# A change to a kernel

A Trainium2 kernel in Tile for eight cores. Each change is traced through the code before it is run; then its result is given, and at the end why.

## The inputs

From the reference program:

~~~python
kernel_name = 'mk_flamingo_gated_d2_seqx_r4_e2530a'
~~~

The reference program's inputs, by name, type and shape, before any split over the cores:

~~~text
x: bfloat16 [8, 112, 256]
ctx_1024: bfloat16 [8, 375, 256]
g_xattn: bfloat16 [2]
g_ffn: bfloat16 [2]
L0_xattn_Wq: bfloat16 [256, 256]
L0_xattn_Wkv: bfloat16 [256, 512]
L0_xattn_Wp: bfloat16 [256, 256]
L0_xattn_bp: bfloat16 [256]
L0_xattn_ln_g: bfloat16 [16]
L0_xattn_ln_b: bfloat16 [16]
L0_ffn_weight: bfloat16 [256, 256]
L0_ffn_aux_weight1: bfloat16 [256, 256]
L0_ffn_aux_weight2: bfloat16 [256, 256]
L0_ffn_bias: bfloat16 [256]
L1_xattn_Wq1: bfloat16 [256, 512]
L1_xattn_Wk1: bfloat16 [256, 512]
L1_xattn_Wv1: bfloat16 [256, 512]
L1_xattn_Wk2: bfloat16 [256, 512]
L1_xattn_Wv2: bfloat16 [256, 512]
L1_xattn_Wo: bfloat16 [512, 256]
L1_xattn_bo: bfloat16 [256]
L1_ffn_gate_w: bfloat16 [8, 256]
L1_ffn_gate_up_proj: bfloat16 [8, 2048, 256]
L1_ffn_down_proj: bfloat16 [8, 256, 1024]
~~~

## The kernel

This version passes the check below.

~~~python
import concourse.bass as bass
from concourse import mybir
BF = mybir.dt.bfloat16
F16 = mybir.dt.float16
F32 = mybir.dt.float32
A = mybir.ActivationFunctionType
OP = mybir.AluOpType
X = mybir.AxisListType.X
GROUP = [list(range(8))]
EPS = 1e-5
ALL = ("core_a", "core_b", "hbm")
T, C = 112, 375
PARTS = ((0, 160), (160, 96))
CAP = 384
CHUNKS = ((0, 1), (0, 1), (0, 2), (0, 2), (1, 3), (1, 3), (2, 3), (2, 3))
LIMITS = (128, 256, 384, 256, 128)
def input_shard_spec():
    return {
        "x": (ALL, None, None),
        "ctx_1024": (ALL, None, None),
        "L1_ffn_gate_up_proj": (ALL, None, None),
        "L1_ffn_down_proj": (ALL, None, None),
    }
def kernel(tc, ins, outs):
    nc = tc.nc
    out = outs[0]
    with (
        tc.sbuf_pool(name="w", bufs=1) as wp,
        tc.sbuf_pool(name="sb", bufs=1) as sp,
        tc.sbuf_pool(name="rot", bufs=3) as rp,
        tc.psum_pool(name="ps", bufs=1) as pp,
    ):
        n_ps = [0]
        wide = tc.psum_pool(name="wide", bufs=1)
        s_pool = [(wide.__enter__(), 2)]
        def psum(tag, shape, dt=F32):
            n_ps[0] += 1
            pool = s_pool[0][0] if tag == "s" else pp
            bufs = {"s": s_pool[0][1], "st": 3}.get(tag, 1)
            return pool.tile(shape, dt, tag=tag, name=f"{tag}{n_ps[0]}", bufs=bufs)
        def sb(name, shape, dt=BF):
            return sp.tile(shape, dt, name=name, tag=name)
        def load(t, src):
            nc.sync.dma_start(out=t, in_=src)
        def rows(key):
            return ins[key].rearrange("(k p) n -> p k n", p=128)
        def wload(key, n):
            t = wp.tile([128, ins[key].shape[0] // 128, n], BF, name=key + "_t", tag=key)
            load(t[:], rows(key))
            return t
        def row(ap):
            return ap.rearrange("(o n) -> o n", o=1)
        ctx_t = sb("ctx_t", [125, 3, 256])
        load(ctx_t[:], ins["ctx_1024"][0].rearrange("(c p) f -> p c f", p=125))
        wk0 = wp.tile([128, 2, 256], BF, name="wk0", tag="wk0")
        load(wk0[:], rows("L0_xattn_Wkv")[:, :, 0:256])
        wq = wload("L0_xattn_Wq", 256)
        x_t = sb("x_t", [T, 256])
        load(x_t[:], ins["x"][0])
        fa1 = wload("L0_ffn_aux_weight1", 256)
        fw = wload("L0_ffn_weight", 256)
        fa2 = wload("L0_ffn_aux_weight2", 256)
        grow = sb("grow", [1, 2, 16])
        load(grow[:, 0, :], row(ins["L0_xattn_ln_g"]))
        load(grow[:, 1, :], row(ins["L0_xattn_ln_b"]))
        wv0 = wp.tile([128, 2, 256], BF, name="wv0", tag="wv0")
        load(wv0[:], rows("L0_xattn_Wkv")[:, :, 256:512])
        gates = sb("gates", [1, 4])
        load(gates[:, 0:2], row(ins["g_xattn"]))
        load(gates[:, 2:4], row(ins["g_ffn"]))
        bias = sb("bias", [1, 3, 256])
        load(bias[:, 0, :], row(ins["L0_xattn_bp"]))
        load(bias[:, 1, :], row(ins["L1_xattn_bo"]))
        load(bias[:, 2, :], row(ins["L0_ffn_bias"]))
        wpj = wload("L0_xattn_Wp", 256)
        wk2 = wload("L1_xattn_Wk2", 512)
        wv2 = wload("L1_xattn_Wv2", 512)
        wq1 = wload("L1_xattn_Wq1", 512)
        wk1 = wload("L1_xattn_Wk1", 512)
        wv1 = wload("L1_xattn_Wv1", 512)
        gun = wp.tile([128, 16, 256], BF, name="gun", tag="gun")
        for z in range(2):
            load(
                gun[:, 8 * z : 8 * z + 8, :],
                ins["L1_ffn_gate_up_proj"][0, 1024 * z : 1024 * (z + 1), :].rearrange("(i p) h -> p i h", p=128),
            )
        wo = wload("L1_xattn_Wo", 256)
        dnn = wp.tile([128, 2, 1024], BF, name="dnn", tag="dnn")
        load(dnn[:], ins["L1_ffn_down_proj"][0].rearrange("(k p) i -> p k i", p=128))
        gw = sb("gw", [8, 256])
        load(gw[:], ins["L1_ffn_gate_w"][:, :])
        order = tc.manual_schedule(
            engines={mybir.EngineType.PE, mybir.EngineType.Activation, mybir.EngineType.DVE}
        )
        order.__enter__()
        pool_order = tc.manual_schedule(engines={mybir.EngineType.Pool})
        pool_order.__enter__()
        ident = sb("ident", [128, 128])
        nc.gpsimd.memset(ident[:], 0.0)
        nc.gpsimd.affine_select(
            out=ident[:], in_=ident[:], compare_op=OP.not_equal, fill=1.0, base=0,
            pattern=[[-1, 128]], channel_multiplier=1,
        )
        nc.scalar.preload_act_table_set("natural_log_exp_and_others")
        identh = sb("identh", [128, 128], F16)
        epsc = sb("epsc", [128, 1], F32)
        nc.vector.memset(epsc[:], EPS)
        mhalf = sb("mhalf", [128, 1], F32)
        nc.vector.memset(mhalf[:], -0.5)
        ones = sb("ones", [128, 128])
        nc.vector.memset(ones[:], 1.0)
        p_dve = nc.vector.partition_id()
        own = bass.ds(p_dve, 1)
        q_nat = sb("q_nat", [T, 16, 32], F16)
        nc.vector.memset(q_nat[:], 0.0)
        k_nat = sb("k_nat", [125, 3, 16, 32], F16)
        nc.vector.memset(k_nat[:], 0.0)
        nc.vector.memset(k_nat[:, :, :, 16:17], 0.25)
        nc.gpsimd.tensor_copy(identh[:], ident[:])
        gro = sb("gro", [1, 2, 4, 32])
        nc.gpsimd.memset(gro[:], 0.0)
        nc.gpsimd.memset(gro[:, 0, :, 16:17], 1.0)
        cen = sb("cen", [128, 2, 256])
        nc.gpsimd.memset(cen[:], -1.0 / 256)
        for k in range(2):
            nc.gpsimd.affine_select(
                out=cen[:, k, :], in_=cen[:, k, :], compare_op=OP.not_equal, fill=1.0 - 1.0 / 256, base=128 * k,
                pattern=[[-1, 256]], channel_multiplier=1,
            )
        def warm_pe(n, tag="o"):
            p = psum(tag, [128, 4, 128])
            for _ in range(n):
                nc.tensor.matmul(p[:], ident[:], ident[:].unsqueeze(1).broadcast_to([128, 4, 128]), start=True, stop=True)
        def ln_stats(src, name, on_act=False):
            st = rp.tile([T, 6], F32, tag="ln_st", name=name + "_st")
            nc.vector.bn_stats(st[:], src)
            mv = rp.tile([T, 2], F32, tag="ln_mv", name=name + "_mv")
            nc.vector.bn_aggr(mv[:], st[:])
            rs = rp.tile([T, 1], F32, tag="ln_rs", name=name + "_rs")
            ve = rp.tile([T, 1], F32, tag="ln_ve", name=name + "_ve")
            if on_act:
                nc.scalar.activation(ve[:], mv[:, 1:2], A.Ln, bias=epsc[0:T, :])
                nc.scalar.activation(rs[:], ve[:], A.Exp, scale=-0.5)
            else:
                nc.vector.tensor_scalar_add(ve[:], mv[:, 1:2], EPS)
                nc.gpsimd.tensor_tensor(rs[:], ve[:], mhalf[0:T, :], op=OP.pow)
            return mv, rs
        def transpose2(dst, src, dt, idt, tag="st"):
            p = psum(tag, [128, 2, T], dt)
            for k in range(2):
                nc.tensor.transpose(p[:, k, :], src[:, k * 128 : (k + 1) * 128], idt[0:T, 0:T])
            nc.vector.tensor_copy(dst, p[:])
        def centre(key, src, mu, eng0, eng1):
            mb = sb("mb" + key, [128, 2, 16], F16)
            eng0.tensor_scalar(mb[:], mu[:], 1.0 / 16, None, op0=OP.mult)
            wc = sb("wc" + key, [128, 2, 16, 16], F16)
            for k, eng in enumerate((eng0, eng1)):
                eng.tensor_tensor(
                    wc[:, k], src[:, k, :].rearrange("p (h d) -> p h d", d=16),
                    mb[:, k, :].unsqueeze(2).broadcast_to([128, 16, 16]), op=OP.subtract,
                )
            return wc
        def sumsq(src_ps, np_, nch, name):
            sq = sb(name + "_sq", [np_, nch, 256], F32)
            nc.scalar.activation(sq[:], src_ps, A.Square)
            ss = sb(name + "_ss", [np_, nch * 16], F32)
            nc.vector.reduce_sum(ss[:], sq[:].rearrange("p c (h d) -> p (c h) d", d=16), axis=X)
            return ss
        def rstd(ss, np_, nch, name):
            ve = sb(name + "_ve", [np_, nch * 16], F32)
            nc.scalar.activation(ve[:], ss[:], A.Ln, bias=epsc[0:np_, :], scale=1.0 / 16)
            rs = sb(name + "_rs", [np_, nch * 16], F32)
            nc.scalar.activation(rs[:], ve[:], A.Exp, scale=-0.5)
            return rs
        def head_scale(dst, src_ps, rs, np_, nch):
            for c in range(nch):
                nc.vector.tensor_tensor(
                    dst[:, c], src_ps[:, c, :].rearrange("p (h d) -> p h d", d=16),
                    rs[:, c * 16 : (c + 1) * 16].unsqueeze(2).broadcast_to([np_, 16, 16]), op=OP.mult,
                )
        wcT = sb("wcT", [128, 2, 256])
        wa1T = sb("wa1T", [128, 2, 256])
        w012 = sb("w012", [128, 2, 256])
        def fold(step, eng, tag="s"):
            lhs, rhs, dst = ((fw, cen, wcT), (fa1, wcT, wa1T), (wa1T, fa2, w012))[step]
            p = psum(tag, [128, 2, 256])
            for m in range(2):
                for k in range(2):
                    nc.tensor.matmul(
                        p[:, m, :], lhs[:, k, m * 128 : (m + 1) * 128], rhs[:, k, :], start=(k == 0), stop=(k == 1)
                    )
            eng(dst[:], p[:])
        warm_pe(2)
        ctxT = sb("ctxT", [128, 2, C])
        for k in range(2):
            pt = psum("st", [128, 3, 128], BF)
            for c in range(3):
                nc.tensor.transpose(pt[:, c, 0:125], ctx_t[:, c, k * 128 : (k + 1) * 128], ident[0:125, 0:125])
            nc.scalar.copy(ctxT[:, k, :].rearrange("p (c f) -> p c f", c=3), pt[:, :, 0:125])
        warm_pe(2)
        muk = sb("muk", [128, 2, 16], F32)
        nc.vector.reduce_sum(muk[:], wk0[:].rearrange("p k (h d) -> p k h d", d=16), axis=X)
        wkc = centre("k", wk0, muk, nc.vector, nc.gpsimd)
        for z in range(2):
            nc.gpsimd.tensor_copy(gro[:, z, :, 0:16], grow[:, z, :].unsqueeze(1).broadcast_to([1, 4, 16]))
        mvx, rsx = ln_stats(x_t[:], "lnx", True)
        v0 = sb("v0", [125, 3, 16, 17], F16)
        nc.gpsimd.memset(v0[:, :, :, 16:17], 1.0)
        kpa = psum("s", [125, 2, 256])
        kpq = psum("s", [125, 2, 512])
        kpb, qp = kpq[:, 0:1, 0:256], kpq[0:T, 1:2, 0:256]
        for c in range(3):
            for k in range(2):
                nc.tensor.matmul(
                    kpa[:, c, :] if c < 2 else kpb[:, 0, :], ctxT[:, k, c * 125 : (c + 1) * 125],
                    wkc[:, k].rearrange("p h d -> p (h d)"), start=(k == 0), stop=(k == 1),
                )
        muq = sb("muq", [128, 2, 16], F32)
        nc.vector.reduce_sum(muq[:], wq[:].rearrange("p k (h d) -> p k h d", d=16), axis=X)
        xn = sb("xn", [T, 256], F16)
        nc.vector.tensor_scalar(xn[:], x_t[:], mvx[:, 0:1], rsx[:], op0=OP.subtract, op1=OP.mult)
        wqc = centre("q", wq, muq, nc.vector, nc.gpsimd)
        warm_pe(2)
        xnT = sb("xnT", [128, 2, T], F16)
        p = psum("st", [128, 2, T], F16)
        for k in range(2):
            nc.tensor.transpose(p[:, k, :], xn[:, k * 128 : (k + 1) * 128], identh[0:T, 0:T])
        ssa = sumsq(kpa[:], 125, 2, "ka")
        nc.scalar.copy(xnT[:], p[:])
        ssb = sumsq(kpb, 125, 1, "kb")
        fold(0, nc.scalar.copy, "o")
        for k in range(2):
            nc.tensor.matmul(
                qp[:, 0, :], xnT[:, k, :], wqc[:, k].rearrange("p h d -> p (h d)"), start=(k == 0), stop=(k == 1)
            )
        gp = psum("st", [128, 2])
        for z in range(2):
            nc.tensor.matmul(
                gp[:, z : z + 1], gro[:, z].rearrange("p a b -> p (a b)"), ones[0:1, 0:1], start=True, stop=True
            )
        gbk = sb("gbk", [128, 2], F32)
        nc.vector.tensor_copy(gbk[:], gp[:])
        gbq = sb("gbq", [128, 2], F32)
        nc.vector.tensor_scalar_mul(gbq[:], gbk[:], 4.0)
        rsa = rstd(ssa, 125, 2, "ka")
        vpa = psum("o", [125, 2, 256])
        vpb = psum("st", [125, 256])
        for c in range(3):
            for k in range(2):
                nc.tensor.matmul(
                    vpa[:, c, :] if c < 2 else vpb[:], ctxT[:, k, c * 125 : (c + 1) * 125],
                    wv0[:, k, :], start=(k == 0), stop=(k == 1),
                )
        head_scale(k_nat[:, 0:1, :, 0:16], kpa[:, 0:1, :], rsa, 125, 1)
        pf1 = []
        fold(1, lambda d, p: pf1.append((d, p)), "st")
        ssq = sumsq(qp, T, 1, "q")
        rsb = rstd(ssb, 125, 1, "kb")
        head_scale(k_nat[:, 1:2, :, 0:16], kpa[:, 1:2, :], rsa[:, 16:32], 125, 1)
        rsq = rstd(ssq, T, 1, "q")
        head_scale(k_nat[:, 2:3, :, 0:16], kpb, rsb, 125, 1)
        head_scale(q_nat[:, :, 0:16].unsqueeze(1), qp, rsq, T, 1)
        P0 = [sb(f"P0_{j}", [125, 3, 128], F16) for j in range(8)]
        P1 = [sb(f"P1_{j}", [125, 4, 128], F16) for j in range(8)]
        for t in P0 + P1:
            nc.gpsimd.memset(t[:, :, T:128], 0.0)
        identf = sb("identf", [T, T], F32)
        nc.gpsimd.tensor_copy(identf[:], ident[0:T, 0:T])
        rules = sb("rules", [1, 14])
        nc.gpsimd.memset(rules[:], 0.0)
        nc.gpsimd.memset(rules[:, 4:8], float(CAP))
        for i, n in enumerate(LIMITS):
            nc.gpsimd.memset(rules[:, 8 + i : 9 + i], -float(n))
        negs = sb("negs", [T, T])
        nc.gpsimd.memset(negs[:], -1.0)
        ovf = sb("ovf", [T, 8, 256])
        nc.gpsimd.memset(ovf[:], 0.0)
        selTa = sb("selTa", [128, CAP // 128, 8, 128])
        nc.gpsimd.memset(selTa[:, :, :, T:128], 0.0)
        dgw = sb("dgw", [T, 8, 128])
        nc.gpsimd.memset(dgw[:, :, T:128], 0.0)
        slots = sb("slots", [T, CAP], F16)
        nc.gpsimd.iota(slots[:], [[1, CAP]], base=1, channel_multiplier=0, allow_small_or_imprecise_dtypes=True)
        slotp = sb("slotp", [128, 3], F32)
        nc.gpsimd.iota(slotp[:], [[128, 3]], base=1, channel_multiplier=1, allow_small_or_imprecise_dtypes=True)
        before = sb("before", [T, T])
        rest = sb("rest", [T, T])
        for t, fill in ((before, 0.0), (rest, 1.0)):
            nc.gpsimd.memset(t[:], 1.0 - fill)
            nc.gpsimd.affine_select(
                out=t[:], in_=t[:], compare_op=OP.is_gt, fill=fill, base=0, pattern=[[1, T]], channel_multiplier=-1,
            )
        QT = sb("QT", [128, 4, T], F16)
        QM = sb("QM", [128, 4, T], F16)
        KT = sb("KT", [128, 4, C], F16)
        def affine(eng, dst, src, g):
            if eng == "v":
                nc.vector.tensor_scalar(dst, src, g[:, 0:1], g[:, 1:2], op0=OP.mult, op1=OP.add)
            else:
                nc.scalar.activation(dst, src, A.Identity, bias=g[:, 1:2], scale=g[:, 0:1])
        def k_group(i, eng):
            p = psum("st", [128, 3, 128], F16)
            for c in range(3):
                nc.tensor.transpose(
                    p[:, c, 0:125], k_nat[:, c, 4 * i : 4 * i + 4, :].rearrange("p h d -> p (h d)"), identh[0:125, 0:125]
                )
            affine(eng, KT[:, i, :].rearrange("p (c f) -> p c f", c=3), p[:, :, 0:125], gbk)
        def q_group(i):
            return q_nat[:, 4 * i : 4 * i + 4, :].rearrange("p h d -> p (h d)")
        k_group(0, "v")
        qt = psum("st", [128, 4, T], F16)
        for i in range(4):
            nc.tensor.transpose(qt[:, i, :], q_group(i), identh[0:T, 0:T])
        affine("v", QT[:, 0, :], qt[:, 0, :], gbq)
        affine("v", QT[:, 1:4, :], qt[:, 1:4, :], gbq)
        nc.scalar.copy(v0[:, 2, :, 0:16], vpb[:].rearrange("p (h d) -> p h d", d=16))
        nc.scalar.copy(*pf1[0])
        nc.scalar.copy(v0[:, 0:2, :, 0:16], vpa[:].rearrange("p c (h d) -> p c h d", d=16))
        ob = psum("o", [128, 512])
        o0 = ob[:, 0:272].rearrange("p (h d) -> p h d", d=17)
        turned_q = [ob[:, 272 + 64 * z : 272 + 64 * z + T // 2].bitcast(F16) for z in range(2)]
        def scores0(g):
            i, jj = g // 2, g % 2
            s = psum("s", [T, 2, 512])
            for j in range(2):
                r = 32 * (2 * jj + j)
                nc.tensor.matmul(
                    s[:, j, 0:C], QT[r : r + 16, i, :], KT[r : r + 16, i, :], start=True, stop=True, tile_position=(r, 0)
                )
            nc.vector.tensor_reduce(q_nat[:, 2 * g : 2 * g + 2, 16], s[:, :, 0:C], axis=X, op=OP.max, negate=True)
        def pv0(h):
            for c in range(3):
                nc.tensor.matmul(o0[:, h, :], P0[h % 8][:, c, :], v0[:, c, h, :], start=(c == 0), stop=(c == 2))
        def shifted0(h0):
            sts = [psum("st", [125, 3, T]) for _ in range(2)]
            for j in range(2):
                for c in range(3):
                    i, r = (h0 + j) // 4, 32 * ((h0 + j) % 4)
                    nc.tensor.matmul(
                        sts[j][:, c, :], KT[r : r + 17, i, c * 125 : (c + 1) * 125], QM[r : r + 17, i, :],
                        start=True, stop=True, tile_position=(r, 0),
                    )
            return sts
        def exp0(h0, sts):
            for j, st in enumerate(sts):
                nc.scalar.activation(P0[(h0 + j) % 8][:, :, 0:T], st[:], A.Exp)
        k_group(1, "a")
        k_group(2, "a")
        scores0(0)
        scores0(1)
        k_group(3, "a")
        def queries(i, eng="a", tag=None, lo=0, n=128):
            pq = psum(tag, [128, T], F16) if tag else turned_q[(i + lo // 64) % 2]
            nc.tensor.transpose(
                pq[0:n, :], q_nat[:, 4 * i : 4 * i + n // 32, :].rearrange("p h d -> p (h d)"), identh[0:T, 0:T]
            )
            affine(eng, QM[lo:n, i, :], pq[lo:n, :], gbq[lo:n])
        a0 = sb("a0", [T, 256], F16)
        a0T = sb("a0T", [128, 2, T], F16)
        def heads_out(k):
            rc = sb(f"rc0_{k}", [T, 8], F32)
            nc.vector.reciprocal(rc[:], o0[0:T, 8 * k : 8 * k + 8, 16])
            ks = slice(128 * k, 128 * k + 128)
            nc.vector.tensor_tensor(
                a0[:, ks].rearrange("p (h d) -> p h d", d=16), o0[0:T, 8 * k : 8 * k + 8, 0:16],
                rc[:].unsqueeze(2).broadcast_to([T, 8, 16]), op=OP.mult,
            )
        def heads_turn(k, tag):
            p = psum(tag, [128, T], F16)
            nc.tensor.transpose(p[:], a0[:, 128 * k : 128 * k + 128], identh[0:T, 0:T])
            nc.vector.tensor_copy(a0T[:, k, :], p[:])
        queries(0, n=64)
        scores0(2)
        queries(0, lo=64)
        scores0(3)
        sh = [shifted0(0)]
        scores0(4)
        exp0(0, sh[0])
        sh.append(shifted0(2))
        exp0(2, sh[1][:1])
        queries(1)
        scores0(5)
        exp0(3, sh[1][1:])
        sh.append(shifted0(4))
        exp0(4, sh[2])
        scores0(6)
        pv0(0)
        pv0(1)
        pv0(2)
        pv0(3)
        queries(2)
        scores0(7)
        sh.append(shifted0(6))
        exp0(6, sh[3])
        sh.append(shifted0(8))
        exp0(8, sh[4])
        queries(3, "v", "s")
        sh.append(shifted0(10))
        exp0(10, sh[5])
        pv0(4)
        pv0(5)
        pv0(6)
        pv0(7)
        heads_out(0)
        sh.append(shifted0(12))
        exp0(12, sh[6])
        sh.append(shifted0(14))
        exp0(14, sh[7])
        for h in range(8, 14):
            pv0(h)
        heads_turn(0, "s")
        nc.scalar.preload_act_table_set("exp_and_others")
        pv0(14)
        pv0(15)
        pj = psum("s", [T, 256])
        nc.tensor.matmul(pj[:], ones[0:1, 0:T], bias[:, 0, :], start=True, stop=False)
        nc.tensor.matmul(pj[:], a0T[:, 0, :], wpj[:, 0, :], start=False, stop=False)
        guT = wp.tile([128, 2, 2048], BF, name="guT", tag="guT")
        dnT = wp.tile([128, 8, 256], BF, name="dnT", tag="dnT")
        def gu_fill(z, q, eng, tag="s"):
            p = psum(tag, [128, 2, 2, 128], BF)
            for k in range(2):
                for i in range(2):
                    nc.tensor.transpose(p[:, k, i, :], gun[:, 8 * z + 2 * q + i, k * 128 : (k + 1) * 128], ident[:])
            c0 = z * 1024 + q * 256
            return lambda: eng(guT[:, :, c0 : c0 + 256].rearrange("p k (i f) -> p k i f", i=2), p[:])
        def dn_fill(q, eng, tag="s"):
            p = psum(tag, [128, 2, 256], BF)
            for i in range(2):
                for k in range(2):
                    nc.tensor.transpose(p[:, i, k * 128 : (k + 1) * 128], dnn[:, k, (2 * q + i) * 128 : (2 * q + i + 1) * 128], ident[:])
            return lambda: eng(dnT[:, 2 * q : 2 * q + 2, :], p[:])
        def k2_fill(i):
            p = psum("s", [128, C])
            for k in range(2):
                nc.tensor.matmul(p[:], wk2[:, k, i * 128 : (i + 1) * 128], ctxT[:, k, :], start=(k == 0), stop=(k == 1))
            return lambda: nc.scalar.copy(KT1[:, i, 112:487], p[:])
        def v2_fill(c):
            p = psum("s", [125, 512])
            for k in range(2):
                nc.tensor.matmul(p[:], ctxT[:, k, c * 125 : (c + 1) * 125], wv2[:, k, :], start=(k == 0), stop=(k == 1))
            return lambda: nc.scalar.copy(v1[:, 1 + c, :, 0:64], p[:].rearrange("p (h d) -> p h d", d=64))
        KT1 = sb("KT1", [128, 4, 487], F16)
        hpad = sb("hpad", [128, 2, 125], F16)
        nc.gpsimd.memset(hpad[:, :, 0:13], 0.0)
        PN = [sb(f"PN_{j}", [T, 500], F16) for j in range(8)]
        for t in PN:
            nc.gpsimd.memset(t[:, 0:13], 0.0)
        v1 = sb("v1", [125, 4, 8, 65], F16)
        nc.gpsimd.memset(v1[:, :, :, 64:65], 1.0)
        gp = psum("st", [T, 4])
        nc.tensor.matmul(gp[:], ones[0:1, 0:T], gates[:], start=True, stop=True)
        tg = sb("tg", [T, 4], F32)
        nc.scalar.activation(tg[:], gp[:], A.Tanh)
        heads_out(1)
        heads_turn(1, "st")
        nc.tensor.matmul(pj[:], a0T[:, 1, :], wpj[:, 1, :], start=False, stop=True)
        fold(2, nc.scalar.copy, "st")
        x1b = sb("x1b", [T, 256])
        nc.vector.scalar_tensor_tensor(x1b[:], pj[:], tg[:, 0:1], x_t[:], op0=OP.mult, op1=OP.add)
        _, rs1 = ln_stats(x1b[:], "ln1")
        x1 = sb("x1", [T, 256], F32)
        nc.vector.scalar_tensor_tensor(x1[:], pj[:], tg[:, 0:1], x_t[:], op0=OP.mult, op1=OP.add)
        wide.__exit__(None, None, None)
        narrow = tc.psum_pool(name="narrow", bufs=1)
        s_pool[0] = (narrow.__enter__(), 4)
        x1T = sb("x1T", [128, 2, T])
        p = psum("st", [128, 2, T], BF)
        for k in range(2):
            nc.tensor.transpose(p[:, k, :], x1b[:, k * 128 : (k + 1) * 128], ident[0:T, 0:T])
        nc.scalar.copy(x1T[:], p[:])
        fbp = psum("st", [T, 256])
        nc.tensor.matmul(fbp[:], ones[0:1, 0:T], bias[:, 2, :], start=True, stop=True)
        fbias = sb("fbias", [T, 256])
        nc.scalar.copy(fbias[:], fbp[:])
        pf = psum("st", [T, 256])
        for k in range(2):
            nc.tensor.matmul(pf[:], x1T[:, k, :], w012[:, k, :], start=(k == 0), stop=(k == 1))
        k2_0 = k2_fill(0)
        k2_0()
        k2_1 = k2_fill(1)
        k2_2 = k2_fill(2)
        gsum = sb("gsum", [8, 1], F32)
        nc.vector.reduce_sum(gsum[:], gw[:], axis=X)
        gmean = sb("gmean", [8, 1], F32)
        nc.vector.tensor_scalar_mul(gmean[:], gsum[:], 1.0 / 256)
        th = sb("th", [T, 256], F32)
        nc.vector.scalar_tensor_tensor(th[:], pf[:], rs1[:], fbias[:], op0=OP.mult, op1=OP.add)
        nc.scalar.activation(th[:], th[:], A.Tanh)
        k2_1()
        k2_2()
        gwc = sb("gwc", [8, 256], F32)
        nc.vector.tensor_scalar(gwc[:], gw[:], gmean[:], None, op0=OP.subtract)
        tgh = sb("tgh", [T, 1], F32)
        nc.vector.tensor_scalar_mul(tgh[:], tg[:, 3:4], 0.5)
        k2_fill(3)()
        gwcT = sb("gwcT", [128, 2, 8], F32)
        p = psum("st", [128, 2, 8])
        for k in range(2):
            nc.tensor.transpose(p[:, k, :], gwc[:, k * 128 : (k + 1) * 128], identf[0:8, 0:8])
        nc.scalar.copy(gwcT[:], p[:])
        v2_fill(0)()
        v2_fill(1)()
        x2 = sb("x2", [T, 256], F32)
        nc.vector.scalar_tensor_tensor(x2[:], th[:], tg[:, 2:3], x1[:], op0=OP.mult, op1=OP.add)
        mv2, rs2 = ln_stats(x2[:], "ln2")
        h2 = sb("h2", [T, 256], F16)
        nc.vector.tensor_scalar(h2[:], x2[:], mv2[:, 0:1], rs2[:], op0=OP.subtract, op1=OP.mult)
        transpose2(hpad[:, :, 13:125], h2[:], F16, identh)
        v2_2 = v2_fill(2)
        QT1 = sb("QT1", [128, 4, T], F16)
        for h in range(2):
            for w, scale in ((wq1, True), (wk1, False)):
                p = psum("st", [128, 2, T])
                for i in range(2):
                    for k in range(2):
                        nc.tensor.matmul(
                            p[:, i, :], w[:, k, (2 * h + i) * 128 : (2 * h + i + 1) * 128], hpad[:, k, 13:125],
                            start=(k == 0), stop=(k == 1),
                        )
                if scale:
                    nc.scalar.mul(QT1[:, 2 * h : 2 * h + 2, :], p[:], 0.125)
                else:
                    nc.vector.tensor_copy(KT1[:, 2 * h : 2 * h + 2, 0:T], p[:])
        v2_2()
        def own_values():
            p = psum("o", [125, 512])
            for k in range(2):
                nc.tensor.matmul(p[:], hpad[:, k, :], wv1[:, k, :], start=(k == 0), stop=(k == 1))
            return lambda: nc.scalar.copy(v1[:, 0, :, 0:64], p[:].rearrange("p (h d) -> p h d", d=64))
        a1 = sb("a1", [T, 8, 64], F16)
        o1 = {}
        fills = [lambda e, t="s", z=z, q=q: gu_fill(z, q, e, t) for q in range(4) for z in range(2)]
        fills += [lambda e, t="s", q=q: dn_fill(q, e, t) for q in range(4)]
        def scores1(h):
            i, r = h // 2, 64 * (h % 2)
            s = psum("s", [T, 512])
            nc.tensor.matmul(
                s[:, 0:487], QT1[r : r + 64, i, :], KT1[r : r + 64, i, :], start=True, stop=True, tile_position=(r, 0)
            )
            m = sb(f"nm{h}", [T, 1], F32)
            nc.vector.tensor_reduce(m[:], s[:, 0:487], axis=X, op=OP.max, negate=True)
            return s, m
        def exp1(h, s, m):
            nc.scalar.activation(PN[h][:, 13:500], s[:, 0:487], A.Exp, bias=m[:])
        def tr1(h, tag):
            st = psum(tag, [125, 4, T], F16)
            for c in range(4):
                nc.tensor.transpose(st[:, c, :], PN[h][:, 125 * c : 125 * c + 125], identh[0:T, 0:T])
            return st
        def evac1(h, st, eng):
            eng(P1[h][:, :, 0:T], st[:])
        def pv1(h):
            half = h // 4
            if half not in o1:
                o1[half] = psum("s" if half else "o", [128, 4, 65])
            for c in range(4):
                nc.tensor.matmul(o1[half][:, h % 4, :], P1[h][:, c, :], v1[:, c, h, :], start=(c == 0), stop=(c == 3))
        def heads_out1(half, between=lambda: None):
            rc = rp.tile([T, 4], F32, tag="rc1", name=f"rc1_{half}")
            nc.vector.reciprocal(rc[:], o1[half][0:T, :, 64])
            between()
            nc.vector.tensor_tensor(
                a1[:, 4 * half : 4 * half + 4, :], o1[half][0:T, :, 0:64],
                rc[:].unsqueeze(2).broadcast_to([T, 4, 64]), op=OP.mult,
            )
        a1T = sb("a1T", [128, 4, T], F16)
        def a1_turn(half):
            pa = psum("st", [128, 2, T], F16)
            for i in range(2):
                h = 4 * half + 2 * i
                nc.tensor.transpose(pa[:, i, :], a1[:, h : h + 2, :].rearrange("p h d -> p (h d)"), identh[0:T, 0:T])
            return lambda: nc.vector.tensor_copy(a1T[:, 2 * half : 2 * half + 2, :], pa[:])
        sm = [scores1(h) for h in range(4)]
        own_v = own_values()
        warm_pe(2, "st")
        ts = []
        for h in range(8):
            exp1(h, *sm[h])
            if h == 1:
                own_v()
            if h < 4:
                sm.append(scores1(h + 4))
            if h < 3:
                ts.append(tr1(h, "st"))
            elif 3 < h < 7:
                ts.append(tr1(h - 1, "s"))
            if h in (3, 4):
                warm_pe(1)
        evac1(0, ts[0], nc.vector.tensor_copy)
        ts.append(tr1(6, "st"))
        evac1(1, ts[1], nc.vector.tensor_copy)
        ts.append(tr1(7, "st"))
        for h in (2, 3, 4, 7):
            evac1(h, ts[h], nc.vector.tensor_copy)
        for h in range(5, 7):
            evac1(h, ts[h], nc.scalar.copy)
        silu = nc.scalar.preload_act_table_set("silu_and_others")
        for h in range(4):
            pv1(h)
        heads_out1(0)
        for h in range(4, 8):
            pv1(h)
        pj = psum("s", [T, 256])
        heads_out1(1, a1_turn(0))
        nc.tensor.matmul(pj[:], ones[0:1, 0:T], bias[:, 1, :], start=True, stop=False)
        for k in range(2):
            nc.tensor.matmul(pj[:], a1T[:, k, :], wo[:, k, :], start=False, stop=False)
        a1_turn(1)()
        fills.pop(0)(nc.scalar.copy)()
        for k in range(2, 4):
            nc.tensor.matmul(pj[:], a1T[:, k, :], wo[:, k, :], start=False, stop=(k == 3))
        fills.pop(0)(nc.scalar.copy)()
        late = fills.pop(0)(nc.scalar.copy)
        x3 = sb("x3", [T, 256], F32)
        nc.vector.scalar_tensor_tensor(x3[:], pj[:], tg[:, 1:2], x2[:], op0=OP.mult, op1=OP.add)
        x3T = sb("x3T", [128, 2, T], F32)
        p = psum("st", [128, 2, T])
        for k in range(2):
            nc.tensor.transpose(p[:, k, :], x3[:, k * 128 : (k + 1) * 128], identf[:])
        nc.scalar.copy(x3T[:], p[:])
        late()
        for n in range(2):
            fills.pop(0)(nc.scalar.copy)()
        mv3, rs3 = ln_stats(x3[:], "ln3")
        lg = psum("st", [T, 8])
        for k in range(2):
            nc.tensor.matmul(lg[:], x3T[:, k, :], gwcT[:, k, :], start=(k == 0), stop=(k == 1))
        pay = sb("pay", [T, 256])
        nc.vector.tensor_scalar(pay[:], x3[:], mv3[:, 0:1], rs3[:], op0=OP.subtract, op1=OP.mult)
        m8 = sb("m8", [T, 8], F32)
        nc.vector.max(m8[:], lg[:])
        chosen = sb("chosen", [T, 8])
        nc.vector.tensor_scalar(chosen[:], lg[:], m8[:, 1:2], None, op0=OP.is_ge)
        pool_order.__exit__(None, None, None)
        toks = sb("toks", [T, 8, 256])
        picks = sb("picks", [T, 8, 8])
        with tc.collective(replica_groups=GROUP, shared_outs=[picks[:], toks[:]], sems=2) as cc:
            recv = list(cc.sems)
            incs = [
                cc.remote_dma_broadcast_einops(dst[:], src[:], remote_sem=sem, repeat="R p f -> S p R f")
                for dst, src, sem in ((picks, chosen, recv[0]), (toks, pay, recv[1]))
            ]
            for dst, sem, inc in zip((picks, toks), recv, incs):
                cc.wait_inc(sem, inc, acquire=[dst[:]])
        nmid = sb("nmid", [T, 1], F32)
        nc.vector.tensor_scalar(nmid[:], m8[:, 0:1], m8[:, 1:2], -0.5, op0=OP.add, op1=OP.mult)
        nmr = sb("nmr", [T, 1], F32)
        nc.vector.tensor_scalar(nmr[:], nmid[:], rs3[:], None, op0=OP.mult)
        lt = sb("lt", [T, 8], F32)
        keep = sb("keep", [T, 8], F32)
        nc.vector.tensor_scalar(keep[:], chosen[:], tgh[:], None, op0=OP.mult)
        cw = sb("cw", [T, 8], F32)
        engs = (nc.scalar.copy, nc.vector.tensor_copy)
        for n in range(5):
            fills.pop(0)(engs[n == 1], "o" if n == 4 else "s")()
            if n == 1:
                nc.scalar.activation(lt[:], lg[:], A.Tanh, bias=nmr[:], scale=rs3[:])
        mine = picks[:, :, own]
        incl = sb("incl", [T, 8])
        nc.vector.tensor_tensor_scan(
            incl[:], ones[0:T, 0:8], mine.rearrange("p r o -> p (r o)"), 0.0, op0=OP.mult, op1=OP.add
        )
        ppos = psum("st", [T, 8])
        nc.tensor.matmul(ppos[:], ones[0:1, 0:T], rules[:, 0:8], start=True, stop=False)
        nc.tensor.matmul(ppos[:], before[:], incl[:], start=False, stop=False)
        nc.tensor.matmul(ppos[:, 1:8], rest[:], incl[:, 0:7], start=False, stop=False)
        nc.tensor.matmul(ppos[:, 4:8], negs[:], incl[:, 7:8].broadcast_to([T, 4]), start=False, stop=True)
        past = psum("st", [1, 6])
        nc.tensor.matmul(past[:], ones[0:1, 0:1], rules[:, 8:14], start=True, stop=False)
        nc.tensor.matmul(past[:, 0:2], ones[0:T, 0:1], incl[:, 1:4:2], start=False, stop=False)
        nc.tensor.matmul(past[:, 2:5], ones[0:T, 0:1], incl[:, 7:8].broadcast_to([T, 3]), start=False, stop=False)
        nc.tensor.matmul(past[:, 3:5], negs[:, 0:1], incl[:, 3:6:2], start=False, stop=True)
        fills.pop(0)(nc.scalar.copy)()
        turned = [psum("st", [128, 4, T]) for _ in range(2)]
        posk = sb("posk", [T, 8], F32)
        nc.vector.scalar_tensor_tensor(
            posk[:].unsqueeze(2), ppos[:].unsqueeze(2), 1.0, mine, op0=OP.add, op1=OP.mult
        )
        poskh = sb("poskh", [T, 8], F16)
        nc.vector.tensor_copy(poskh[:], posk[:])
        posb = sb("posb", [128, 8, T], F16)
        for z, p in enumerate(turned):
            for r in range(4):
                nc.tensor.matmul(
                    p[:, r, :], poskh[:, 4 * z + r : 4 * z + r + 1].broadcast_to([T, 128]), identh[0:T, 0:T],
                    start=True, stop=True,
                )
            nc.scalar.copy(posb[:, 4 * z : 4 * z + 4, :], p[:])
        cnt = sb("cnt", [1, 1], mybir.dt.int32)
        nc.vector.tensor_reduce(cnt[:], past[:], axis=X, op=OP.max)
        ysend = [sb(f"ysend{h}", [T, 8, n]) for h, (_, n) in enumerate(PARTS)]
        nch = CAP // 128
        act = sb("act", [128, 8, CAP])
        ys = sb("ys", [128, nch, 256])
        def gate_up(it, xg, dst, n, tag, key):
            gt = psum("s", [128, 512])
            up = psum(tag, [128, 512])
            for z, p in enumerate((gt, up)):
                for k in range(2):
                    nc.tensor.matmul(
                        p[:, 0:n], guT[:, k, z * 1024 + it * 128 : z * 1024 + (it + 1) * 128], xg[k],
                        start=(k == 0), stop=(k == 1),
                    )
            sg = rp.tile([128, 512], BF, tag="sg", name=f"sg{key}_{it}")
            nc.scalar.activation(sg[:, 0:n], gt[:, 0:n], A.Silu)
            nc.vector.tensor_tensor(dst, up[:, 0:n], sg[:, 0:n], op=OP.mult)
        def all_tokens():
            xall = sb("xall", [128, 2, 8 * T])
            actall = sb("actall", [128, 8, 8 * T])
            n = 4 * T
            for z in range(2):
                p = psum("s", [128, 2, 4, T], BF)
                for k in range(2):
                    for r in range(4):
                        nc.tensor.transpose(p[:, k, r, :], toks[:, 4 * z + r, k * 128 : (k + 1) * 128], ident[0:T, 0:T])
                nc.vector.tensor_copy(
                    xall[:, :, z * n : (z + 1) * n].rearrange("p k (r t) -> p k r t", r=4), p[:]
                )
            for z in range(2):
                for it in range(8):
                    gate_up(
                        it, [xall[:, k, z * n : (z + 1) * n] for k in range(2)],
                        actall[:, it, z * n : (z + 1) * n], n, "s", f"all{z}",
                    )
            for r in range(8):
                y = psum("s", [T, 256])
                for it in range(8):
                    nc.tensor.matmul(
                        y[:], actall[:, it, r * T : (r + 1) * T], dnT[:, it, :], start=(it == 0), stop=(it == 7)
                    )
                nc.vector.tensor_copy(ovf[:, r, :], y[:])
        sel = sb("sel", [T, 8, CAP])
        xs = [psum("st", [128, 512]), psum("o", [128, 512])]
        ranks = [2, 6, 0, 1, 7, 3, 4, 5]
        for r in ranks:
            lo, hi = 128 * CHUNKS[r][0], 128 * CHUNKS[r][1]
            if r == ranks[0]:
                lo, hi = 0, CAP
            nc.vector.tensor_scalar(sel[:, r, lo:hi], slots[:, lo:hi], posk[:, r : r + 1], None, op0=OP.is_equal)
            for k in range(2):
                nc.tensor.matmul(
                    xs[k][:, lo:hi], toks[:, r, k * 128 : (k + 1) * 128], sel[:, r, lo:hi],
                    start=(r == ranks[0]), stop=(r == ranks[-1]),
                )
        over = nc.values_load(
            cnt[:],
            engines=[
                mybir.EngineType.PE, mybir.EngineType.Activation, mybir.EngineType.DVE, mybir.EngineType.Pool,
            ],
            min_val=0, max_val=8 * T,
        )
        with tc.If(over > 0):
            fills[0](nc.scalar.copy)()
            all_tokens()
        def turned_sel(c):
            at = [r for r in range(8) if CHUNKS[r][0] <= c < CHUNKS[r][1]]
            r0, r1 = at[0], at[-1] + 1
            nc.vector.tensor_scalar(
                selTa[:, c, r0:r1, 0:T], posb[:, r0:r1, :], slotp[:, c : c + 1], None, op0=OP.is_equal
            )
        turned_sel(0)
        turned_sel(1)
        xg = [sb(f"xg{k}", [128, CAP]) for k in range(2)]
        nc.scalar.copy(xg[0][:], xs[0][:, 0:CAP])
        nc.vector.tensor_copy(xg[1][:], xs[1][:, 0:CAP])
        turned_sel(2)
        fills.pop(0)(nc.scalar.copy)()
        nc.vector.scalar_tensor_tensor(cw[:], lt[:], 1.0, keep[:], op0=OP.add, op1=OP.mult)
        for it in range(8):
            gate_up(it, [t[:] for t in xg], act[:, it, :], CAP, "st", "")
            nc.vector.tensor_scalar(dgw[:, it, 0:T], ident[0:T, 0:T], cw[:, it : it + 1], None, op0=OP.mult)
        def down(c, y, its, part):
            c0, n = part
            for it in its:
                nc.tensor.matmul(
                    y[:, 0:n], act[:, it, 128 * c : 128 * c + 128], dnT[:, it, c0 : c0 + n],
                    start=(it == 0), stop=(it == 7),
                )
        def down_evac(eng, y, part, c):
            c0, n = part
            (nc.scalar.copy, nc.vector.tensor_copy)[eng](ys[:, c, c0 : c0 + n], y[:, 0:n])
        def second_down(c):
            y = psum("s", [128, 256])
            down(c, y, range(8), PARTS[1])
            down_evac(c // 2, y, PARTS[1], c)
        def back(h, y, r0):
            for r in (r0, r0 + 1):
                lo, hi = CHUNKS[r]
                for c in range(lo, hi):
                    nc.tensor.matmul(
                        y[:, r - r0, :], selTa[:, c, r, :], ys[:, c, PARTS[h][0] : sum(PARTS[h])],
                        start=(c == lo), stop=(c == hi - 1),
                    )
        yp = [psum("st", [128, 256]) for _ in range(3)]
        for c in range(2):
            down(c, yp[c], range(7), PARTS[0])
        for c in range(2):
            down(c, yp[c], [7], PARTS[0])
        for c in range(2):
            down_evac(c, yp[c], PARTS[0], c)
        down(2, yp[2], range(8), PARTS[0])
        down_evac(0, yp[2], PARTS[0], 2)
        for h in range(2):
            for r0 in (0, 2, 4, 6):
                y = psum("s" if r0 == 6 * (1 - h) else "st", [128, 2, PARTS[h][1]])
                back(h, y, r0)
                (nc.scalar.copy, nc.vector.tensor_copy)[r0 // 2 % 2](ysend[h][:, r0 : r0 + 2, :], y[0:T])
                if h == 0 and r0 == 2:
                    second_down(0)
            if h == 0:
                for c in range(1, nch):
                    second_down(c)
        with tc.If(over > 0):
            for h, (c0, n) in enumerate(PARTS):
                nc.gpsimd.tensor_copy(ysend[h][:], ovf[:, :, c0 : c0 + n])
        yrecv = [sb(f"yrecv{h}", [T, 8, n]) for h, (_, n) in enumerate(PARTS)]
        fin = [sb(f"fin{h}", [T, n]) for h, (_, n) in enumerate(PARTS)]
        full = sb("full", [T, 8, 256])
        dsts = [full[:, :, c0 : c0 + n] for c0, n in PARTS]
        with tc.collective(replica_groups=GROUP, shared_outs=[t[:] for t in yrecv] + dsts, sems=4) as cc:
            sems = list(cc.sems)
            incs = [
                cc.remote_dma_broadcast_einops(t[:], f[:], remote_sem=sem, rearrange="R P S F -> S P R F")
                for t, f, sem in zip(yrecv, ysend, sems)
            ]
            for h, (c0, n) in enumerate(PARTS):
                cc.wait_inc(sems[h], incs[h], acquire=[yrecv[h][:]])
                yo = psum("st", [128, n])
                for e in range(8):
                    nc.tensor.matmul(yo[:], dgw[:, e, :], yrecv[h][:, e, :], start=(e == 0), stop=(e == 7))
                nc.vector.tensor_tensor(fin[h][:], yo[0:T], x3[:, c0 : c0 + n], op=OP.add)
                incs.append(
                    cc.remote_dma_broadcast_einops(dsts[h], fin[h][:], remote_sem=sems[2 + h], repeat="R p f -> S p R f")
                )
            for h in range(2):
                cc.wait_inc(sems[2 + h], incs[2 + h], acquire=[dsts[h]])
        nc.sync.dma_start(out=out[:, :, :].rearrange("r p f -> p r f"), in_=full[:])
        order.__exit__(None, None, None)
        narrow.__exit__(None, None, None)
~~~

## The check

Each version is built for the chip and then run in the instruction-level simulator with its race detector on. The run must end, and the outputs must be finite and agree with the reference within bounds. A version can fail by a data race, a semaphore race, a deadlock, NaN or inf, wrong values, a read of memory that it has not written, or a refusal by the build. The simulator fills memory that was never written with NaN and refuses most reads of bytes that still belong to an earlier tile. Tile gives a tile its slot at its first write; tiles of one tag take their slots in the order in which the code first writes them, while other ready work may be reordered; a deadlock over slots is found when the kernel is built.

## Change 1, to the kernel above

~~~diff
--- before.py
+++ after.py
@@ -613,33 +613,39 @@
         fills.pop(0)(nc.scalar.copy)()
         late = fills.pop(0)(nc.scalar.copy)
         x3 = sb("x3", [T, 256], F32)
-        nc.vector.scalar_tensor_tensor(x3[:], pj[:], tg[:, 1:2], x2[:], op0=OP.mult, op1=OP.add)
+        for k in range(2):
+            nc.vector.scalar_tensor_tensor(
+                x3[:, k * 128 : (k + 1) * 128], pj[:, k * 128 : (k + 1) * 128], tg[:, 1:2],
+                x2[:, k * 128 : (k + 1) * 128], op0=OP.mult, op1=OP.add,
+            )
         x3T = sb("x3T", [128, 2, T], F32)
-        p = psum("st", [128, 2, T])
-        for k in range(2):
-            nc.tensor.transpose(p[:, k, :], x3[:, k * 128 : (k + 1) * 128], identf[:])
-        nc.scalar.copy(x3T[:], p[:])
+        for k in range(2):
+            p = psum("st", [128, T])
+            nc.tensor.transpose(p[:], x3[:, k * 128 : (k + 1) * 128], identf[:])
+            nc.scalar.copy(x3T[:, k, :], p[:])
         late()
+        note = sb("note", [T, 9])
+        chosen = note[:, 0:8]
+        mv3, rs3 = ln_stats(x3[:], "ln3")
+        lg = psum("st", [T, 8])
+        for k in range(2):
+            nc.tensor.matmul(lg[:], x3T[:, k, :], gwcT[:, k, :], start=(k == 0), stop=(k == 1))
         for n in range(2):
             fills.pop(0)(nc.scalar.copy)()
-        mv3, rs3 = ln_stats(x3[:], "ln3")
-        lg = psum("st", [T, 8])
-        for k in range(2):
-            nc.tensor.matmul(lg[:], x3T[:, k, :], gwcT[:, k, :], start=(k == 0), stop=(k == 1))
         pay = sb("pay", [T, 256])
-        nc.vector.tensor_scalar(pay[:], x3[:], mv3[:, 0:1], rs3[:], op0=OP.subtract, op1=OP.mult)
+        nc.vector.tensor_scalar(pay[:], x3[:], mv3[:, 0:1], None, op0=OP.subtract)
         m8 = sb("m8", [T, 8], F32)
         nc.vector.max(m8[:], lg[:])
-        chosen = sb("chosen", [T, 8])
-        nc.vector.tensor_scalar(chosen[:], lg[:], m8[:, 1:2], None, op0=OP.is_ge)
+        nc.vector.tensor_scalar(chosen, lg[:], m8[:, 1:2], None, op0=OP.is_ge)
+        nc.vector.tensor_copy(note[:, 8:9], rs3[:])
         pool_order.__exit__(None, None, None)
         toks = sb("toks", [T, 8, 256])
-        picks = sb("picks", [T, 8, 8])
+        picks = sb("picks", [T, 8, 9])
         with tc.collective(replica_groups=GROUP, shared_outs=[picks[:], toks[:]], sems=2) as cc:
             recv = list(cc.sems)
             incs = [
                 cc.remote_dma_broadcast_einops(dst[:], src[:], remote_sem=sem, repeat="R p f -> S p R f")
-                for dst, src, sem in ((picks, chosen, recv[0]), (toks, pay, recv[1]))
+                for dst, src, sem in ((picks, note, recv[0]), (toks, pay, recv[1]))
             ]
             for dst, sem, inc in zip((picks, toks), recv, incs):
                 cc.wait_inc(sem, inc, acquire=[dst[:]])
@@ -649,7 +655,7 @@
         nc.vector.tensor_scalar(nmr[:], nmid[:], rs3[:], None, op0=OP.mult)
         lt = sb("lt", [T, 8], F32)
         keep = sb("keep", [T, 8], F32)
-        nc.vector.tensor_scalar(keep[:], chosen[:], tgh[:], None, op0=OP.mult)
+        nc.vector.tensor_scalar(keep[:], chosen, tgh[:], None, op0=OP.mult)
         cw = sb("cw", [T, 8], F32)
         engs = (nc.scalar.copy, nc.vector.tensor_copy)
         for n in range(5):
@@ -708,12 +714,17 @@
         def all_tokens():
             xall = sb("xall", [128, 2, 8 * T])
             actall = sb("actall", [128, 8, 8 * T])
+            scaled = sb("scaled", [T, 8, 256])
+            for r in range(8):
+                nc.vector.tensor_scalar(
+                    scaled[:, r, :], toks[:, r, :], scales[:, r : r + 1], None, op0=OP.mult
+                )
             n = 4 * T
             for z in range(2):
                 p = psum("s", [128, 2, 4, T], BF)
                 for k in range(2):
                     for r in range(4):
-                        nc.tensor.transpose(p[:, k, r, :], toks[:, 4 * z + r, k * 128 : (k + 1) * 128], ident[0:T, 0:T])
+                        nc.tensor.transpose(p[:, k, r, :], scaled[:, 4 * z + r, k * 128 : (k + 1) * 128], ident[0:T, 0:T])
                 nc.vector.tensor_copy(
                     xall[:, :, z * n : (z + 1) * n].rearrange("p k (r t) -> p k r t", r=4), p[:]
                 )
@@ -731,13 +742,18 @@
                     )
                 nc.vector.tensor_copy(ovf[:, r, :], y[:])
         sel = sb("sel", [T, 8, CAP])
+        scales = sb("scales", [T, 8], F32)
+        nc.vector.tensor_copy(scales[:].unsqueeze(2), picks[:, :, 8:9])
         xs = [psum("st", [128, 512]), psum("o", [128, 512])]
         ranks = [2, 6, 0, 1, 7, 3, 4, 5]
         for r in ranks:
             lo, hi = 128 * CHUNKS[r][0], 128 * CHUNKS[r][1]
             if r == ranks[0]:
                 lo, hi = 0, CAP
-            nc.vector.tensor_scalar(sel[:, r, lo:hi], slots[:, lo:hi], posk[:, r : r + 1], None, op0=OP.is_equal)
+            nc.vector.tensor_scalar(
+                sel[:, r, lo:hi], slots[:, lo:hi], posk[:, r : r + 1], scales[:, r : r + 1],
+                op0=OP.is_equal, op1=OP.mult,
+            )
             for k in range(2):
                 nc.tensor.matmul(
                     xs[k][:, lo:hi], toks[:, r, k * 128 : (k + 1) * 128], sel[:, r, lo:hi],
~~~

### Trace

1. Hunks in order.
 - `x3` is computed in two 128-column halves. `x3T` goes through two `st` tiles `[128, T]` instead of one `[128, 2, T]`.
 - `note [T, 9]` BF is new, and `chosen` becomes the view `note[:, 0:8]`. `ln_stats` and the `lg` matmuls move above the two fills. `pay` loses its `rs3` factor, and `note[:, 8:9]` takes `rs3`.
 - `picks` grows to `[T, 8, 9]`, and the broadcast source becomes `note`.
 - `keep` reads `chosen` without `[:]`.
 - `all_tokens` gains `scaled [T, 8, 256]`.
 - `scales [T, 8]` F32 is new, and `sel` gains `op1=OP.mult` by `scales`.

2. Halved `x3`. Trip k=0 writes columns 0:128 from `pj[:, 0:128]` and `x2[:, 0:128]`; trip k=1 writes 128:256. Together they cover all 256 columns. Each has one PSUM tensor input (`pj`), one SBUF tensor and the pointer scalar `tg[:, 1:2]`. The Trainium skill allows a VectorE instruction one PSUM tensor input, so both are legal. `pj` is closed by its `stop=(k == 3)` matmul, which Tile orders before the DVE reads. Nothing in this hunk is left unwritten.

3. `x3T` slots. Tag `st` has 3 buffers. The two earlier `a1_turn` tiles are emptied by DVE copies that precede `x3` on DVE. Then `p` for k=0, `p` for k=1 and `lg` take slots. Could PE wait for a slot whose release lies behind it? Each `p` is freed by the Act copy right after its transpose, and just before it the Act queue holds only copies of tiles PE has already filled. Each `p` is 112·4 = 448 bytes, inside one 2 KiB bank. Transpose input `x3` and output `p` are both F32, and `identf` is `[T, T]` F32. Rows `x3T[:, 0, :]` and `x3T[:, 1, :]` are both written before the `lg` matmuls read them.

4. Later `st` order: `lg`, `ppos`, `past`, `turned[0]`, `turned[1]`, `xs[0]`. `lg` lives until the Act `lt` activation at n=1. `ppos` and `past` can use the two slots of `p`. `turned[0]` can use the `lg` slot: `lt` is emitted on Act before the `turned` copies, and its inputs `nmr` and `rs3` come from DVE and Pool work emitted earlier. `turned[1]` can use the slot of `ppos`, which `posk` reads, and PE's `turned` matmuls already depend on `poskh`. `xs[0]` can use the slot of `past` after the DVE reduce into `cnt`. No cycle appears.

5. Moved `lg` ahead of the fills. The fills use `s`, with 4 buffers. The order of `s` tiles is the same: `pj`, two fills, `late`, two fills. `late()` still empties its tile on Act before the next two copies. On Act the order is copy k=0, copy k=1, `late`, fill, fill; on PE it is transposes, `lg`, fills. `lg` needs only the two copies. The moved `ln_stats` reads the whole `x3`, and its Pool `pow` still falls before `pool_order.__exit__`. `ln_rs` has 3 buffers and no later request, so `rs3` remains valid for `note` and for `lt`.

6. `note`. Columns 0:8 are written by `nc.vector.tensor_scalar(chosen, ...)` and column 8 by `nc.vector.tensor_copy(note[:, 8:9], rs3[:])`; both come before the collective takes `src[:]` of `note`. All 9 columns are defined. The name `chosen` is now an AP, and its only later reader is `keep`, adjusted to `chosen`. `pay` is fully written too.

7. Broadcast shape. Source `[T, 9]` repeats to `[T, 8, 9]`, matching `picks[:]`, which is also the `shared_outs` entry. Are 18-byte rows at offsets 0, 18, ..., 126 legal? The Trainium skill requires an operand to start at a multiple of its element size; 18·r is a multiple of 2. Each rank names its own row once. `incs` comes from the call, and the two semaphores and their `acquire` lists are otherwise as before, so the count follows the transfer.

8. `mine = picks[:, :, own]` with partition id 0..7. Columns 0..7 are the choices; column 8 is never reached by `own`. The row step is now 9, and `(r o)` merges a size-1 axis, giving step 9, count 8. `posk` multiplies by `mine`, still 0 or 1. The positions are unaffected by the scale column.

9. `scales`. `nc.vector.tensor_copy(scales[:].unsqueeze(2), picks[:, :, 8:9])` copies `[T, 8, 1]`, emitted after the `acquire` on `picks` and before the first `sel`. In the `sel` instruction both pointer scalars, `posk` and `scales`, are F32; the Trainium skill demands that two `[P, 1]` scalars share a dtype. The first trip r=2 writes 0:384, a middle trip r=1 writes 0:128, and the last r=5 writes 128:384; each matmul reads the same `lo:hi`. Unmatched entries are 0 times a finite scale, so 0.

10. Values. Before, `toks` was the normalised row and `sel` one-hot. Now the product is (x3 − mean)·rs, formed once in `xs`. Does `sel` serve as a one-hot elsewhere? The return path uses `selTa`, built from `posb` by its own `is_equal`, so rs is not applied twice. `cw` uses `lt`, scaled by the local F32 `rs3`. Extra error: `rs3` is rounded to BF once, exact again when copied to F32 and into `sel`, and `xg` is rounded once more. Each is about 2^-9 relative, comparable with the BF roundings already present. The routing itself uses `lg` in F32 and is unchanged.

11. Overflow branch. `all_tokens` is called after `scales` is written. `scaled` gets all 8 rows before the transposes read `scaled[:, 4 * z + r, ...]`; BF input, BF PSUM output, BF `ident`. `scaled` is not read outside the branch. It adds 8·256·2 = 4096 bytes per partition. A rough sum gives about 44 KiB for `w` and 140 to 150 KiB for the rest, against about 208 KiB usable, leaving more than 10 KiB.

12. Weighing. No certain fault and no schedule-dependent one was found. The riskiest new access is the ninth column of `picks`, read into `scales`; it is closed by `nc.vector.tensor_copy(note[:, 8:9], rs3[:])` before the broadcast and by the `acquire` on `picks` after it. The remaining doubt is the added BF rounding of the scale and the 18-byte remote rows. The forecast is that the version passes.

Verdict before the run: it passes the check (chance of passing: 84 in 100).

### Result

The version passed the check.

## Why change 1 passed

A near version produced NaN or inf:

~~~text
concourse.bass_interp.WorkerFailure: Worker process crashed during simulation: 4 (exit code 1), 8 (exit code 1)
Worker 4 raised bass_rust.NonfiniteError: note_928 has 1 nan elements, 0.08928571428571429%
(The other workers' errors are in this exception's `raised`, and on stderr.)
~~~

From that version to this one (the hunks that bear on the fault; 3 others are left out):

~~~diff
--- before.py
+++ after.py
@@ -132,11 +132,10 @@
             for _ in range(n):
                 nc.tensor.matmul(p[:], ident[:], ident[:].unsqueeze(1).broadcast_to([128, 4, 128]), start=True, stop=True)
-        def ln_stats(src, name, on_act=False, rs=None):
+        def ln_stats(src, name, on_act=False):
             st = rp.tile([T, 6], F32, tag="ln_st", name=name + "_st")
             nc.vector.bn_stats(st[:], src)
             mv = rp.tile([T, 2], F32, tag="ln_mv", name=name + "_mv")
             nc.vector.bn_aggr(mv[:], st[:])
-            if rs is None:
-                rs = rp.tile([T, 1], F32, tag="ln_rs", name=name + "_rs")
+            rs = rp.tile([T, 1], F32, tag="ln_rs", name=name + "_rs")
             ve = rp.tile([T, 1], F32, tag="ln_ve", name=name + "_ve")
             if on_act:
@@ -626,7 +625,7 @@
             nc.scalar.copy(x3T[:, k, :], p[:])
         late()
-        note = sb("note", [T, 10])
-        chosen, rs3 = note[:, 0:8], note[:, 8:10].bitcast(F32)
-        mv3, _ = ln_stats(x3[:], "ln3", rs=rs3)
+        note = sb("note", [T, 9])
+        chosen = note[:, 0:8]
+        mv3, rs3 = ln_stats(x3[:], "ln3")
         lg = psum("st", [T, 8])
         for k in range(2):
@@ -639,7 +638,8 @@
         nc.vector.max(m8[:], lg[:])
         nc.vector.tensor_scalar(chosen, lg[:], m8[:, 1:2], None, op0=OP.is_ge)
+        nc.vector.tensor_copy(note[:, 8:9], rs3[:])
         pool_order.__exit__(None, None, None)
         toks = sb("toks", [T, 8, 256])
-        picks = sb("picks", [T, 8, 10])
+        picks = sb("picks", [T, 8, 9])
         with tc.collective(replica_groups=GROUP, shared_outs=[picks[:], toks[:]], sems=2) as cc:
             recv = list(cc.sems)
@@ -743,4 +743,6 @@
                 nc.vector.tensor_copy(ovf[:, r, :], y[:])
         sel = sb("sel", [T, 8, CAP])
+        scales = sb("scales", [T, 8], F32)
+        nc.vector.tensor_copy(scales[:].unsqueeze(2), picks[:, :, 8:9])
         xs = [psum("st", [128, 512]), psum("o", [128, 512])]
         ranks = [2, 6, 0, 1, 7, 3, 4, 5]
@@ -750,5 +752,5 @@
                 lo, hi = 0, CAP
             nc.vector.tensor_scalar(
-                sel[:, r, lo:hi], slots[:, lo:hi], posk[:, r : r + 1], picks[:, r, 8:10].bitcast(F32),
+                sel[:, r, lo:hi], slots[:, lo:hi], posk[:, r : r + 1], scales[:, r : r + 1],
                 op0=OP.is_equal, op1=OP.mult,
             )
~~~

The easiest place to break is the route of the row scale through a BF buffer. Here `nc.vector.tensor_copy(note[:, 8:9], rs3[:])` converts the F32 value to one BF number. It is sent from `note`, arrives in `picks`, and is widened into `scales` before `sel` reads it. A finite F32 of ordinary size stays finite in BF.

The near version sent the F32 bits instead: `note` had 10 columns, and `rs3` was `note[:, 8:10].bitcast(F32)`. Each half was then also a BF element. A half that holds a value's low mantissa bits can carry eight ones where BF keeps its exponent, which reads as NaN or inf although the F32 is finite.

The message fits: `note_928` has 1 NaN, and 1 of 112·10 = 1120 elements is 0.0893 %. An element never written is unlikely, since `chosen` and `rs3` cover all ten columns. The deciding rule follows from that count, which is of BF elements: the simulator judges the finiteness of what is sent in the dtype of the operand sent, here `note[:]` in BF.

A copy that moves those bytes unchanged would keep the F32 value; the near version on a chip was not run.

Rounding the scale adds error of about 2^-9, and the check accepted it. The routing logits stay F32.

The trace in hindsight. The forecast was right. Step 12 named the ninth column and the `tensor_copy` that fills it, and step 6 showed that all 9 columns are written; step 10 followed the value's rounding. The trace weighed the column's coverage, ordering and precision and did not consider raw F32 bits in a BF tile, which this version avoids. The result settles step 12's two doubts for the simulator: the BF rounding of the scale is within bounds and the 18-byte rows are accepted. The pass does not show whether `all_tokens` was entered.

To carry over. When an F32 value is packed into a BF tile to share a transfer, check whether it is converted or bitcast: under a bitcast each half is also a BF element, and the simulator's finiteness check can reject a sound value.
